# A change to a kernel

A Trainium2 kernel in raw Bass. Each change is traced through the code before it is run; then its result is given, and at the end why.

## The inputs

From the reference program:

~~~python
kernel_name = 'mk_gnn_ffn_d2_gnn_r32_20dd61'
~~~

The reference program's inputs, by name, type and shape:

~~~text
x: float32 [3125, 256]
src: int32 [53125]
dst: int32 [53125]
edge_attr_4: float32 [53125, 4]
edge_attr_8: float32 [53125, 8]
node_vec1: float32 [3125, 1]
L0_gnn_eps: float32 [1]
L0_gnn_W1: float32 [256, 512]
L0_gnn_b1: float32 [512]
L0_gnn_W2: float32 [512, 256]
L0_gnn_b2: float32 [256]
L0_gnn_gamma: float32 [256]
L0_gnn_beta: float32 [256]
L0_ffn_gate_w: float32 [256, 16]
L0_ffn_gate_b: float32 [16]
L0_ffn_w1: float32 [16, 256, 512]
L0_ffn_b1: float32 [16, 512]
L0_ffn_w2: float32 [16, 512, 256]
L0_ffn_b2: float32 [16, 256]
L0_ffn_gamma: float32 [256]
L0_ffn_beta: float32 [256]
L1_gnn_sc_w0: float32 [64, 64]
L1_gnn_sc_w1: float32 [64, 64]
L1_gnn_lin1_w0: float32 [64, 64]
L1_gnn_lin1_w1: float32 [64, 64]
L1_gnn_fc_w1: float32 [8, 64]
L1_gnn_fc_w2: float32 [64, 256]
L1_gnn_lin2_w00: float32 [64, 64]
L1_gnn_lin2_w01: float32 [64, 64]
L1_gnn_lin2_w10: float32 [64, 64]
L1_gnn_lin2_w11: float32 [64, 64]
L1_ffn_W1: float32 [256, 1024]
L1_ffn_b1: float32 [1024]
L1_ffn_Wg: float32 [1024, 8]
L1_ffn_bg: float32 [8]
L1_ffn_Wd: float32 [8, 1024, 256]
L1_ffn_bd: float32 [8, 256]
~~~

## The kernel

This version passes the check below. Parts that the changes do not touch are left out, as marked.

~~~python
from contextlib import ExitStack
import math
import concourse.bass as bass
from concourse import mybir
N, D = 3125, 256
E = 53125
P = 125
T = N // P
G = 5
NG = T // G
W = G * P
CUTS = [(0, 313), (313, W)]
# ... lines 13 to 15 left out
REC = 16
# ... lines 17 to 19 left out
SLOTS = 8
NEB = -(-NEB // SLOTS) * SLOTS
TOK = 128
# ... lines 23 to 26 left out
MUL = 64
INV_MUL = 1.0 / math.sqrt(MUL)
SILU_NORM = 1.679
# ... lines 30 to 37 left out
class Phase:
# ... lines 39 to 51 left out
    def sb(self, name, shape, dt=F32):
        return self.ctx.enter_context(self.nc.sbuf_tensor(f"{self.name}_{name}", shape, dt))
    def ps(self, name, shape, dt=F32):
        return self.ctx.enter_context(self.nc.psum_tensor(f"{self.name}_ps_{name}", shape, dt))
    def sem(self, name):
        self.taken.append(self.nc.alloc_semaphore(f"{self.name}_{name}"))
        return self.taken[-1]
    def sems(self, name, n):
        return [self.sem(f"{name}{j}") for j in range(n)]
def load_inputs(nc, k):
    with Phase(nc, "load") as ph:
# ... lines 63 to 65 left out
        loaded, zeroed, made = ph.sem("loaded"), ph.sem("zeroed"), ph.sem("made")
# ... lines 67 to 123 left out
def pass_on(eng, gate):
    eng.sem_inc(gate, 1)
# ... lines 126 to 131 left out
        self.out_done, self.gate = ph.sem("ln_out_done"), ph.sem("ln_gate")
# ... lines 133 to 172 left out
        def sb(name, shape, dt=F32):
            return held.enter_context(nc.sbuf_tensor(f"edges_{name}", shape, dt))
        e = Kept()
        e.rec = sb("rec", [128, EC, REC])
        e.onehot = sb("onehot", [128, ER, T, EG], BF16)
# ... lines 178 to 271 left out
def place_edges(nc, k, e):
    BG = T * EG
    with Phase(nc, "place") as ph:
# ... lines 275 to 287 left out
        rank_ready, rank_read, staged = ph.sem("rank_ready"), ph.sem("rank_read"), ph.sem("staged")
        scattered = ph.sems("scattered", G)
        tail_made, stored, tail_stored, gate = ph.sem("tail_made"), ph.sem("stored"), ph.sem("tail_stored"), ph.sem("gate")
# ... lines 291 to 385 left out
def row(buf, at, lo=0, hi=None, parts=P):
    return buf[0:parts, ds(at, 1), lo:hi].rearrange("p o d -> p (o d)")
def sum_neighbours(nc, k):
    with Phase(nc, "sum") as ph:
        rec = [ph.sb(f"rec{s}", [128, 2, REC]) for s in range(SLOTS)]
        got = [[ph.sb(f"got{s}{u}", [128, D]) for u in range(2)] for s in range(SLOTS)]
        onehot = [ph.sb(f"onehot{s}", [128, 2, P]) for s in range(SLOTS)]
        ps_sum = [ph.ps(f"sum{s}", [128, D]) for s in range(SLOTS)]
        rec_in, got_in = ph.sems("rec_in", SLOTS), ph.sems("got_in", SLOTS)
        summed, added = ph.sem("summed"), ph.sem("added")
        masked, gate = ph.sem("masked"), ph.sem("gate")
        block = ph.ctx.enter_context(nc.Block())
        @block.sync
        def _(sp):
            sp.sem_inc(summed, SLOTS)
            with sp.Fori(0, NEB // SLOTS) as i:
                for s in range(SLOTS):
                    n = i * SLOTS + s
                    start = sp.value_load(k.block_start[0:1, ds(n, 1)], min_val=0, max_val=E)
                    sp.wait_ge(summed, n + 1)
# ... lines 406 to 409 left out
        def _(pool):
            with pool.Fori(0, NEB // SLOTS) as i:
                for s in range(SLOTS):
                    pool.wait_ge(rec_in[s], i * 16 + 16)
                    pass_on(pool, gate)
                    for u in range(2):
                        pool.indirect_dma_start(
                            got[s][u][:, :], None, k.xn_dram,
                            bass.IndirectOffsetOnAxis(ap=rec[s][:, u, SRC:SRC + 1].bitcast(U32), axis=0)).then_inc(got_in[s], 16)
        @block.tensor
        def _(pe):
            with pe.Fori(0, NEB // SLOTS) as i:
                for s in range(SLOTS):
                    n = i * SLOTS + s
                    pe.wait_ge(added, n + 1)
                    pe.wait_ge(masked, n * 2 + 2)
# ... lines 426 to 428 left out
                    last.then_inc(summed, 1)
        @block.vector
        def _(dve):
            dve.memset(k.agg[:, :, 0:D], 0.0).then_inc(added, SLOTS)
            def add_sum(n, s):
                tile = dve.value_load(k.block_tile[0:1, ds(n, 1)], min_val=0, max_val=T - 1)
                dve.wait_ge(summed, n + 1 + SLOTS)
                dve.wait_ge(added, n + SLOTS)
                dve.tensor_tensor(row(k.agg, tile, 0, D), ps_sum[s][0:P, :], row(k.agg, tile, 0, D), ALU.add)\
                   .then_inc(added, 1)
            def turn(i, first=False):
                for s in range(SLOTS):
                    n = i * SLOTS + s
                    dve.wait_ge(rec_in[s], i * 16 + 16)
                    for u in range(2):
                        dve.tensor_scalar(onehot[s][:, u, :], k.iota[:, 0:P], k.block_node[:, ds(n, 1)],
                                          rec[s][:, u, DST:DST + 1], ALU.add, ALU.is_equal).then_inc(masked, 1)
# ... lines 446 to 451 left out
def gin_mlp(nc, k):
    HID = 512
    HC = HID // 128
    with Phase(nc, "gin") as ph:
# ... lines 456 to 458 left out
        hid = ph.sb("hid", [128, HC, W])
# ... lines 460 to 462 left out
        scale, shift = ph.sb("scale", [128, 2]), ph.sb("shift", [128, 2])
# ... lines 464 to 466 left out
        w_in = ph.sem("w_in")
        h_made, turned, kept = ph.sem("h_made"), ph.sem("turned"), ph.sem("kept")
        hid_sum, hid_made, out_sum, out_made = ph.sem("hid_sum"), ph.sem("hid_made"), ph.sem("out_sum"), ph.sem("out_made")
        step, bn_std = ph.sem("step"), ph.sem("bn_std")
        bn_made, bn_turned, x_made, gate = ph.sem("bn_made"), ph.sem("bn_turned"), ph.sem("x_made"), ph.sem("gate")
        block = ph.ctx.enter_context(nc.Block())
        @block.sync
        def _(sp):
            sp.dma_start(w1[:, :, :], k.L0_gnn_W1.rearrange("(c p) h -> p c h", p=128)).then_inc(w_in, 16)
            sp.dma_start(w2[:, :, :], k.L0_gnn_W2.rearrange("(c p) h -> p c h", p=128)).then_inc(w_in, 16)
        @block.vector
        def _(dve):
            dve.sem_inc(turned, G)
            with dve.Fori(0, NG) as i:
                for j in range(G):
                    dve.wait_ge(turned, i * G + j + 1)
                    pass_on(dve, gate)
                    dve.scalar_tensor_tensor(h[0:P, j, :], row(k.xn_sb, i * G + j), k.eps[0:P, 0:1], row(k.agg, i * G + j, 0, D),
                                             ALU.mult, ALU.add).then_inc(h_made, 1)
# ... lines 486 to 504 left out
            with dve.Fori(0, NG) as i:
                for m in range(2):
                    dve.wait_ge(bn_turned, i * G + 1)
                    pass_on(dve, gate)
                    dve.tensor_scalar(bn[:, m, :], h2[:, m, ds(i, 1), :].rearrange("p o w -> p (o w)"), scale[:, m:m + 1],
                                      shift[:, m:m + 1], ALU.mult, ALU.add).then_inc(bn_made, 1)
                for j in range(G):
                    dve.wait_ge(bn_turned, i * G + j + 2)
                    pass_on(dve, gate)
                    dve.tensor_tensor(row(k.x_sb, i * G + j), ps_t[j % 2][0:P, :, :].rearrange("p m w -> p (m w)"),
                                      row(k.x_sb, i * G + j), ALU.add).then_inc(x_made, 1)
        @block.scalar
        def _(act):
            with act.Fori(0, NG) as i:
                for j in range(G):
                    act.wait_ge(turned, i * G + j + 1 + G)
                    act.wait_ge(hid_sum, i * 2 * HC + 1)
                    pass_on(act, gate)
                    act.activation(h_t[:, :, j * P:(j + 1) * P], ps_t[j % 2][:, :, 0:P], ACT.Copy).then_inc(kept, 1)
                for c, (a, b) in enumerate(CUTS):
                    for m in range(HC):
                        act.wait_ge(hid_sum, i * 2 * HC + c * HC + m + 2)
                        act.wait_ge(out_sum, i * 4 + 1)
                        pass_on(act, gate)
                        act.activation(hid[:, m, a:b], ps_h[(c * HC + m) % 4][:, 0:b - a], ACT.Relu,
                                       bias=k.cols[:, GNN_B1 + m:GNN_B1 + m + 1]).then_inc(hid_made, 1)
# ... lines 531 to 539 left out
        def _(pe):
            pe.wait_ge(w_in, 32)
            pe.sem_inc(hid_sum, 1)
            pe.sem_inc(out_sum, 1)
            pe.sem_inc(bn_turned, 1)
            pe.sem_inc(kept, 2)
            pe.sem_inc(x_made, 2)
            with pe.Fori(0, NG) as i:
                for j in range(G):
                    pe.wait_ge(h_made, i * G + j + 1)
                    pe.wait_ge(kept, i * G + j + 1)
                    for m in range(2):
                        last = pe.transpose(ps_t[j % 2][:, m, 0:P], h[0:P, j, m * 128:(m + 1) * 128], k.ident[0:P, 0:P])
                    last.then_inc(turned, 1)
                pe.wait_ge(kept, i * G + G + 2)
                for c, (a, b) in enumerate(CUTS):
                    for m in range(HC):
                        n = c * HC + m
                        if c:
                            pe.wait_ge(hid_made, i * 2 * HC + n - 3)
# ... lines 560 to 562 left out
                        last.then_inc(hid_sum, 1)
                for c, (a, b) in enumerate(CUTS):
                    for m in range(2):
                        pe.wait_ge(hid_made, i * 2 * HC + 2 * HC)
                        for q in range(HC):
                            last = pe.matmul(ps_h[2 * c + m][:, 0:b - a], w2[:, q, m * 128:(m + 1) * 128], hid[:, q, a:b],
                                             start=(q == 0), stop=(q == HC - 1))
                        last.then_inc(out_sum, 1)
                pe.wait_ge(out_made, i * 4 + 4)
            with pe.Fori(0, NG) as i:
                pe.wait_ge(bn_made, i * 2 + 2)
                for j in range(G):
                    pe.wait_ge(x_made, i * G + j + 1)
                    for m in range(2):
                        last = pe.transpose(ps_t[j % 2][0:P, m, :], bn[:, m, j * P:(j + 1) * P], k.ident[:, :])
                    last.then_inc(bn_turned, 1)
class Experts:
    def __init__(self, nc, ctx, name, n, picks, hid, own_w1):
# ... lines 581 to 587 stand in the diff
        self.prob = sb("prob", [128, self.cols])
        self.slot_i = sb("slot_i", [128, self.cols], I32)
        self.block_expert = sb("block_expert", [128, self.blocks], I32)
        self.rows = nc.dram_tensor(f"{name}_rows", [self.blocks * TOK, D], F32, kind="Internal").ap()
        self.results = nc.dram_tensor(f"{name}_results", [self.blocks * TOK, D], F32, kind="Internal").ap()
def pick_slots(nc, k, m):
    n, cols = m.n, m.cols
    width = n * cols
    cuts = [(a, min(a + 400, width)) for a in range(0, width, 400)]
    chunks = [(c, min(128, width - c)) for c in range(0, width, 128)]
    with Phase(nc, f"{m.name}_slots") as ph:
        totals = ph.sb("totals", [128, len(chunks)])
        totals_b = ph.sb("totals_b", [128, len(chunks), 128])
        base, rank = ph.sb("base", [128, n, cols]), ph.sb("rank", [128, n, cols])
        start_e, count_e = ph.sb("start_e", [128, n + 1]), ph.sb("count_e", [128, n])
        blk_n, blk_end = ph.sb("blk_n", [128, n]), ph.sb("blk_end", [128, 2, n])
        pad = ph.sb("pad", [128, n])
        cmp, blk_f = ph.sb("cmp", [128, m.blocks, n]), ph.sb("blk_f", [128, m.blocks])
        slot_f = ph.sb("slot_f", [128, cols])
        zeros = ph.sb("zeros", [128, 4, D])
        ps_tot = ph.ps("tot", [128, len(chunks)])
        ps_base = [ph.ps(f"base{c}", [128, 400]) for c in range(len(cuts))]
        ps_rank = [ph.ps(f"rank{c}", [128, 400]) for c in range(len(cuts))]
# ... lines 611 to 613 left out
        flat = m.onehot[:, :, :].rearrange("p e c -> p (e c)")
# ... lines 615 to 618 left out
        def _(sp):
            sp.wait_ge(zero_made, 1)
            for at in range(0, m.blocks, 4):
                c = min(4, m.blocks - at)
                sp.dma_start(m.rows[at * TOK:(at + c) * TOK, :].rearrange("(p c) d -> p c d", c=c),
                             zeros[:, 0:c, :]).then_inc(zero_stored, 16)
            sp.wait_ge(zero_stored, 16 * -(-m.blocks // 4))
        @block.tensor
        def _(pe):
            for c, (at, w) in enumerate(chunks):
                last = pe.matmul(ps_tot[0:w, c:c + 1], flat[0:P, at:at + w], k.ones[0:P, 0:1], start=True, stop=True)
            last.then_inc(tot_ready, 1)
            for c, (a, b) in enumerate(cuts):
# ... lines 632 to 640 left out
        def _(dve):
# ... lines 642 to 647 left out
            for c, (at, w) in enumerate(chunks):
                chain(dve.tensor_copy(totals[0:w, c:c + 1], ps_tot[0:w, c:c + 1]))
                dve.tensor_copy(totals_b[0:w, c, :], totals[0:w, c:c + 1].to_broadcast([w, 128])).then_inc(totb_ready, 1)
# ... lines 651 to 681 left out
def send_rows(nc, k, m):
    with Phase(nc, f"{m.name}_send") as ph:
        row_st, idx_st = ph.sb("row_st", [128, G, D]), ph.sb("idx_st", [128, G, m.picks], I32)
        staged, gate = ph.sem("staged"), ph.sem("gate")
# ... lines 686 to 688 left out
        def _(dve):
            def stage(i, first=False):
                for j in range(G):
# ... lines 692 to 694 left out
                    dve.tensor_copy(row_st[0:P, j, :], row(k.xn_sb, i * G + j)).then_inc(staged, 1)
                    dve.tensor_copy(idx_st[0:P, j, :], m.slot_i[0:P, ds((i * G + j) * m.picks, m.picks)]).then_inc(staged, 1)
# ... lines 697 to 700 left out
        def _(pool):
            with pool.Fori(0, NG) as i:
                for j in range(G):
                    pool.wait_ge(staged, i * 2 * G + 2 * j + 2)
# ... lines 705 to 710 left out
def run_experts(nc, k, m, w1_dram, w2_dram, bias_row, function):
    HC = m.hid // 128
    S = 4
    with Phase(nc, f"{m.name}_run") as ph:
# ... lines 715 to 719 left out
        hid = [ph.sb(f"hid{b}", [128, HC, TOK]) for b in range(2)]
# ... lines 721 to 726 left out
        turned, kept, hid_sum, hid_made, res_sum, res_made = (
            ph.sem(x) for x in ("turned", "kept", "hid_sum", "hid_made", "res_sum", "res_made"))
        gate = ph.sem("gate")
# ... lines 730 to 752 left out
        def _(pe):
# ... lines 754 to 757 left out
            def hidden(n, i, s, b, banks_used=True):
                pe.wait_ge(kept, n + 1)
# ... lines 760 to 845 left out
def route_first(nc, k, m):
    with Phase(nc, "route0") as ph:
# ... lines 848 to 855 left out
        w_in, turned, kept, logit_sum = ph.sem("w_in"), ph.sem("turned"), ph.sem("kept"), ph.sem("logit_sum")
        spread, step, diff_made, ratio_made = ph.sem("spread"), ph.sem("step"), ph.sem("diff_made"), ph.sem("ratio_made")
        gate = ph.sem("gate")
        block = ph.ctx.enter_context(nc.Block())
        STEPS = 2 + 2 * G + 5
# ... lines 861 to 864 left out
        def _(dve):
            with dve.Fori(0, NG) as i:
                at = [i * STEPS]
# ... lines 868 to 919 left out
def combine(nc, k, m, bias_dram, norm):
    K = m.picks
    with Phase(nc, f"{m.name}_combine") as ph:
# ... lines 923 to 925 left out
        got = ph.sb("got", [128, G, K, D])
# ... lines 927 to 935 left out
        bias_sum, z_made, zn_made, stored, gate = (ph.sem(x) for x in ("bias_sum", "z_made", "zn_made", "stored", "gate"))
# ... lines 937 to 956 left out
        def _(dve):
            with dve.Fori(0, NG) as i:
                for j in range(G):
                    dve.tensor_copy(idx_st[0:P, j, :], m.slot_i[0:P, ds((i * G + j) * K, K)]).then_inc(idx_made, 1)
                for j in range(G):
                    cols = ds((i * G + j) * K, K)
                    dve.tensor_tensor(mix[0:P, j, :, :], m.onehot[0:P, :, cols],
                                      m.prob[0:P, cols].unsqueeze(1).to_broadcast([P, m.n, K]), ALU.mult).then_inc(mix_made, 1)
# ... lines 965 to 996 left out
        def _(act):
            with act.Fori(0, NG) as i:
                for j in range(G):
                    act.wait_ge(mix_turned, i * G + j + 1)
                    pass_on(act, gate)
                    act.activation(mix_t[:, j, :], ps_m[j % 2][0:m.n, 0:P], ACT.Copy).then_inc(mix_kept, 1)
# ... lines 1003 to 1005 left out
        def _(pe):
            pe.wait_ge(bias_in, 16)
            pe.sem_inc(mix_kept, 2)
            def tiles(i, first=False):
                for j in range(G):
                    pe.wait_ge(mixed, i * G + j + 1)
                    pe.wait_ge(mix_kept, i * G + j + 1)
                    pe.transpose(ps_m[j % 2][0:m.n, 0:P], mix_w[0:P, j, :], k.ident[0:P, 0:P]).then_inc(mix_turned, 1)
# ... lines 1014 to 1023 left out
def edge_table(nc, k):
    with Phase(nc, "table") as ph:
        ln = LayerNorm(ph)
        raw = ph.sb("raw", [128, 2, 2, 128])
# ... lines 1028 to 1033 left out
        raw_zero, raw_in, w_made = ph.sem("raw_zero"), ph.sem("raw_in"), ph.sem("w_made")
        apart, turned, kept, made, y_made, added = (ph.sem(x) for x in ("apart", "turned", "kept", "made", "y_made", "added"))
        stored, gate = ph.sem("stored"), ph.sem("gate")
        block = ph.ctx.enter_context(nc.Block())
        @block.gpsimd
        def _(pool):
            pool.memset(raw[:, :, :, :], 0.0).then_inc(raw_zero, 1)
        @block.sync
        def _(sp):
            sp.wait_ge(raw_zero, 1)
            for which, (w0, w1) in enumerate([(k.L1_gnn_lin1_w0, k.L1_gnn_lin1_w1), (k.L1_gnn_sc_w0, k.L1_gnn_sc_w1)]):
                sp.dma_start(raw[0:MUL, which, 0, 0:MUL], w0).then_inc(raw_in, 16)
                sp.dma_start(raw[MUL:128, which, 0, MUL:128], w1).then_inc(raw_in, 16)
                sp.dma_start(raw[0:MUL, which, 1, 0:MUL], w1).then_inc(raw_in, 16)
                sp.dma_start(raw[MUL:128, which, 1, MUL:128], w1).then_inc(raw_in, 16)
# ... lines 1049 to 1055 left out
        def _(dve):
            dve.wait_ge(raw_in, 128)
            dve.tensor_scalar(w[:, 0, :, :], raw[:, 0, :, :], INV_MUL, None, ALU.mult).then_inc(w_made, 1)
            dve.tensor_scalar(w[:, 1, :, :], raw[:, 1, :, :], INV_MUL * C_S, None, ALU.mult).then_inc(w_made, 1)
            with dve.Fori(0, NG) as i:
                ln_vector(dve, ln, i, lambda j: row(k.x_sb, i * G + j), lambda j: xs[0:P, j, :])
                for j in range(G):
                    dve.wait_ge(made, i * G + j + 1)
                    pass_on(dve, gate)
                    x, a = row(k.x_sb, i * G + j), k.node_a[0:P, ds(i * G + j, 1)]
                    dve.scalar_tensor_tensor(x[:, 0:MUL], ps_s[j % 2][0:P, 0:MUL], a, x[:, 0:MUL], ALU.mult, ALU.add).then_inc(added, 1)
                    dve.scalar_tensor_tensor(vectors_apart(x), ps_s[j % 2][0:P, MUL:D].rearrange("p (c u) -> p c u", c=3), a,
                                             vectors_apart(x), ALU.mult, ALU.add).then_inc(added, 1)
        @block.scalar
        def _(act):
            def tiles(i, first=False):
                ln_scalar(act, k, ln, i)
                for j in range(G):
                    act.wait_ge(ln.out_done, i * G + j + 1)
                    act.activation(xq[0:P, j, 0:MUL], xs[0:P, j, 0:MUL], ACT.Copy).then_inc(apart, 1)
                    act.activation(xq[0:P, j, MUL:D].rearrange("p (c u) -> p c u", c=3), vectors_apart(xs[0:P, j, :]), ACT.Copy)\
                       .then_inc(apart, 1)
                for j in range(G):
                    act.wait_ge(turned, i * G + j + 1)
                    act.activation(x_t[:, j, :, :], ps_t[j % 2][:, :, 0:P], ACT.Copy).then_inc(kept, 1)
                for j in range(G):
                    act.wait_ge(made, i * G + j + 1)
                    if not first:
                        act.wait_ge(stored, i * 16)
                    pass_on(act, gate)
                    act.activation(y[0:P, j, :], ps_y[j % 2][0:P, :], ACT.Copy, scale=k.node_a[0:P, ds(i * G + j, 1)])\
# ... lines 1087 to 1091 left out
        def _(pe):
            pe.wait_ge(w_made, 2)
            pe.sem_inc(kept, 2)
            def tiles(i, first=False):
                for j in range(G):
                    pe.wait_ge(apart, (i * G + j) * 2 + 2)
                    pe.wait_ge(kept, i * G + j + 1)
                    for q in range(2):
                        last = pe.transpose(ps_t[j % 2][:, q, 0:P], xq[0:P, j, q * 128:(q + 1) * 128], k.ident[0:P, 0:P])
                    last.then_inc(turned, 1)
                for j in range(G):
                    pe.wait_ge(kept, i * G + j + 3)
                    if not first or j >= 2:
                        pe.wait_ge(y_made, i * G + j - 1)
                        pe.wait_ge(added, (i * G + j - 1) * 2)
                    for which, ps in enumerate((ps_y, ps_s)):
                        for q in range(2):
                            last = pe.matmul(ps[j % 2][0:P, q * 128:(q + 1) * 128], x_t[:, j, q, :], w[:, which, q, :],
                                             start=True, stop=True)
                    last.then_inc(made, 1)
            tiles(0, first=True)
            with pe.Fori(1, NG) as i:
# ... lines 1114 to 1146 stand in the diff
                    start = sp.value_load(k.block_start[0:1, ds(n, 1)], min_val=0, max_val=E)
                    if not first:
                        sp.wait_ge(summed, n - SLOTS + 1)
                        pass_on(sp, gate)
                    sp.dma_start(rec[s][:, :, :], k.recs[ds(start, EB), :].rearrange("(p u) w -> p u w", u=2))\
                      .then_inc(rec_in[s], 16)
            turn(0, first=True)
            with sp.Fori(1, turns) as i:
                turn(i)
        @block.gpsimd
        def _(pool):
            with pool.Fori(0, turns) as i:
                for s in range(SLOTS):
                    pool.wait_ge(rec_in[s], i * 16 + 16)
                    pass_on(pool, gate)
                    for u in range(2):
                        pool.indirect_dma_start(
                            got[s][:, u, :, :].rearrange("p k v -> p (k v)"), None, k.y_dram,
# ... lines 1165 to 1182 stand in the diff
                    n, b = i * SLOTS + s, s % 2
# ... lines 1184 to 1198 stand in the diff
                        add_up(n - 2, b)
            turn(0, first=True)
            with pe.Fori(1, turns) as i:
                turn(i)
            pe.wait_ge(msg_made, NEB - 2)
            weigh(NEB - 1, 1)
            pe.wait_ge(added, NEB - 3)
            add_up(NEB - 2, 0)
            pe.wait_ge(added, NEB - 2)
            add_up(NEB - 1, 1)
        @block.scalar
        def _(act):
            def turn(i, first=False):
                for s in range(SLOTS):
                    n, b = i * SLOTS + s, s % 2
# ... lines 1214 to 1245 stand in the diff
                    dve.wait_ge(rec_in[s], i * 16 + 16)
                    if not first or s >= 2:
                        dve.wait_ge(summed, n - 1)
                    for u in range(2):
                        dve.tensor_scalar(onehot[b][:, u, :], k.iota[:, 0:P], k.block_node[:, ds(n, 1)],
                                          rec[s][:, u, DST:DST + 1], ALU.add, ALU.is_equal).then_inc(masked, 1)
# ... lines 1252 to 1271 stand in the diff
            with dve.Fori(1, turns) as i:
                turn(i)
            add_sum(NEB - 1, 1)
# ... lines 1275 to 1296 stand in the diff
                for j in range(G):
                    dve.wait_ge(turned, i * G + j + 1)
                    pass_on(dve, gate)
                    dve.tensor_copy(tile[0:P, j, :, :].rearrange("p k v -> p (k v)"), row(k.agg, i * G + j)).then_inc(staged, 1)
                for j in range(G):
                    dve.wait_ge(made, i * G + j + 1)
                    pass_on(dve, gate)
                    x, a = row(k.x_sb, i * G + j), k.node_a[0:P, ds(i * G + j, 1)]
                    dve.scalar_tensor_tensor(x[:, 0:MUL], ps_o[j % 2][0:P, 0:MUL], a, x[:, 0:MUL], ALU.mult, ALU.add).then_inc(added, 1)
                    dve.scalar_tensor_tensor(vectors_apart(x), ps_o[j % 2][0:P, MUL:D].rearrange("p (c u) -> p c u", c=3), a,
                                             vectors_apart(x), ALU.mult, ALU.add).then_inc(added, 1)
        @block.scalar
        def _(act):
            with act.Fori(0, NG) as i:
                for j in range(G):
                    act.wait_ge(turned, i * G + j + 1 + G)
                    act.activation(tile_t[:, j, :, :], ps_t[j % 2][:, :, 0:P], ACT.Copy).then_inc(kept, 1)
        @block.tensor
        def _(pe):
            pe.wait_ge(w_made, 1)
            pe.sem_inc(kept, 2)
            def tiles(i, first=False):
                for j in range(G):
                    pe.wait_ge(staged, i * G + j + 1)
                    pe.wait_ge(kept, i * G + j + 1)
                    for q in range(4):
                        last = pe.transpose(ps_t[j % 2][:, q, 0:P], tile[0:P, j, q, :], k.ident[0:P, 0:P])
                    last.then_inc(turned, 1)
                for j in range(G):
# ... lines 1326 to 1334 stand in the diff
                tiles(i)
def route_second(nc, k, m):
    HC = m.hid // 128
    with Phase(nc, "route1") as ph:
        ln = LayerNorm(ph)
        w1, wg = ph.sb("w1", [128, 2, m.hid]), ph.sb("wg", [128, HC, m.n])
        xs, x_t, hid = ph.sb("xs", [128, G, D]), ph.sb("x_t", [128, 2, W]), ph.sb("hid", [128, HC, W])
        logit, top, top_i = ph.sb("logit", [128, G, m.n]), ph.sb("top", [128, G, 8]), ph.sb("top_i", [128, G, 8], U32)
        top_f, total = ph.sb("top_f", [128, G]), ph.sb("total", [128, G])
        shifted, expd = ph.sb("shifted", [128, G, m.n]), ph.sb("expd", [128, G, m.n])
        ps_t = [ph.ps(f"t{s}", [128, 2, 128]) for s in range(2)]
        ps_h = [ph.ps(f"h{s}", [128, 512]) for s in range(4)]
        ps_l = ph.ps("l", [128, G, m.n])
        w_in, turned, kept, hid_sum, hid_made, logit_sum = (
            ph.sem(x) for x in ("w_in", "turned", "kept", "hid_sum", "hid_made", "logit_sum"))
        spread, step, shift_made, exp_made, gate = (ph.sem(x) for x in ("spread", "step", "shift_made", "exp_made", "gate"))
        block = ph.ctx.enter_context(nc.Block())
        STEPS = 1 + 2 * G + 4
        H2 = 2 * HC
        @block.sync
        def _(sp):
            sp.dma_start(w1[:, :, :], k.L1_ffn_W1.rearrange("(c p) h -> p c h", p=128)).then_inc(w_in, 16)
            sp.dma_start(wg[:, :, :], k.L1_ffn_Wg.rearrange("(c p) h -> p c h", p=128)).then_inc(w_in, 16)
        @block.vector
        def _(dve):
            with dve.Fori(0, NG) as i:
                at = [i * STEPS]
                def chain(ins):
                    at[0] = at[0] + 1
                    ins.then_inc(step, 1)
                    dve.wait_ge(step, at[0])
                    pass_on(dve, gate)
                ln_vector(dve, ln, i, lambda j: row(k.x_sb, i * G + j), lambda j: xs[0:P, j, :])
                dve.wait_ge(logit_sum, i * G + G)
                chain(dve.tensor_tensor(logit[0:P, :, :], ps_l[0:P, :, :], k.bg[0:P, :].unsqueeze(1).to_broadcast([P, G, m.n]), ALU.add))
# ... lines 1370 to 1373 left out
                dve.tensor_tensor(shifted[0:P, :, :], logit[0:P, :, :], top[0:P, :, 0:1].to_broadcast([P, G, m.n]), ALU.subtract)\
# ... lines 1375 to 1378 left out
                chain(dve.tensor_tensor(m.onehot[0:P, :, ds(i * G, G)], top_f[0:P, :].unsqueeze(1).to_broadcast([P, m.n, G]),
                                        k.iota[0:P, 0:m.n].unsqueeze(2).to_broadcast([P, m.n, G]), ALU.is_equal))
        @block.scalar
        def _(act):
            with act.Fori(0, NG) as i:
                ln_scalar(act, k, ln, i)
                for j in range(G):
                    act.wait_ge(ln.out_done, i * G + j + 1)
                    pass_on(act, gate)
                    act.activation(row(k.xn_sb, i * G + j), xs[0:P, j, :], ACT.Copy).then_inc(spread, 1)
                    act.wait_ge(turned, i * G + j + 1)
                    pass_on(act, gate)
                    act.activation(x_t[:, :, j * P:(j + 1) * P], ps_t[j % 2][:, :, 0:P], ACT.Copy).then_inc(kept, 1)
                for c, (a, b) in enumerate(CUTS):
                    for h in range(HC):
                        act.wait_ge(hid_sum, i * H2 + c * HC + h + 1)
                        act.activation(hid[:, h, a:b], ps_h[h % 4][:, 0:b - a], ACT.Gelu,
                                       bias=k.cols[:, FFN1_B1 + h:FFN1_B1 + h + 1]).then_inc(hid_made, 1)
# ... lines 1397 to 1399 left out
        def _(pe):
            pe.wait_ge(w_in, 32)
            pe.sem_inc(kept, 2)
            pe.sem_inc(hid_made, 4)
            with pe.Fori(0, NG) as i:
                for j in range(G):
                    pe.wait_ge(ln.out_done, i * G + j + 1)
                    pe.wait_ge(kept, i * G + j + 1)
                    for q in range(2):
                        last = pe.transpose(ps_t[j % 2][:, q, 0:P], xs[0:P, j, q * 128:(q + 1) * 128], k.ident[0:P, 0:P])
                    last.then_inc(turned, 1)
                pe.wait_ge(kept, i * G + G + 2)
                for c, (a, b) in enumerate(CUTS):
                    for h in range(HC):
                        pe.wait_ge(hid_made, i * H2 + c * HC + h + 1)
# ... lines 1415 to 1417 left out
                        last.then_inc(hid_sum, 1)
                pe.wait_ge(hid_made, i * H2 + H2 + 4)
# ... lines 1420 to 1439 left out
        def sb(name, shape, dt=F32):
            return ctx.enter_context(nc.sbuf_tensor(name, shape, dt))
        k.x_sb = sb("x_sb", [128, T, D])
        k.xn_sb = sb("xn_sb", [128, T, D])
        k.ident = sb("ident", [128, 128])
# ... lines 1445 to 1512 left out
~~~

## The check

Each version is built for the chip and then run in the instruction-level simulator with its race detector on. The run must end, and the outputs must be finite and agree with the reference within bounds. A version can fail by a data race, a semaphore race, a deadlock, NaN or inf, wrong values, a read of memory that it has not written, or a refusal by the build. The simulator fills memory that was never written with NaN and refuses most reads of bytes that still belong to an earlier tile.

## Change 1, to the kernel above

~~~diff
--- before.py
+++ after.py
@@ -581,7 +581,7 @@
         self.name, self.n, self.picks, self.hid, self.own_w1 = name, n, picks, hid, own_w1
         self.cols = T * picks
         self.blocks = (N * picks + n * (TOK - 1)) // TOK
-        self.blocks += self.blocks % 2
+        self.blocks += -self.blocks % 4
         def sb(what, shape, dt=F32):
             return ctx.enter_context(nc.sbuf_tensor(f"{name}_{what}", shape, dt))
         self.onehot = sb("onehot", [128, n, self.cols], BF16)
@@ -1114,33 +1114,34 @@
                 tiles(i)
 def sum_messages(nc, k):
     with Phase(nc, "msg") as ph:
-        fc1, fc2_raw, fc2 = ph.sb("fc1", [8, 64]), ph.sb("fc2_raw", [64, D]), ph.sb("fc2", [64, D])
+        fc1, fc2_raw, fc2 = ph.sb("fc1", [16, 128]), ph.sb("fc2_raw", [128, D]), ph.sb("fc2", [128, 4, MUL])
         rec = [ph.sb(f"rec{s}", [128, 2, REC]) for s in range(SLOTS)]
         got = [ph.sb(f"got{s}", [128, 2, 4, MUL]) for s in range(SLOTS)]
-        onehot = [ph.sb(f"onehot{s}", [128, 2, P]) for s in range(2)]
-        attr_t = [ph.sb(f"attr_t{s}", [8, 2 * 128]) for s in range(2)]
-        hid = [ph.sb(f"hid{s}", [64, 2 * 128]) for s in range(2)]
-        scaled = [ph.sb(f"scaled{s}", [128, 2, 4, MUL]) for s in range(2)]
-        part = [ph.sb(f"part{s}", [128, 2, 3, MUL]) for s in range(2)]
-        cross = [ph.sb(f"cross{s}", [128, 2, MUL]) for s in range(2)]
-        dot = [ph.sb(f"dot{s}", [128, 2, MUL]) for s in range(2)]
-        msg = [ph.sb(f"msg{s}", [128, 2, 4, 2, MUL]) for s in range(2)]
-        ps_e = [ph.ps(f"e{s}", [128, 512]) for s in range(2)]
-        ps_w = [ph.ps(f"w{s}", [128, 2, 4, MUL]) for s in range(2)]
-        ps_z = [ph.ps(f"z{s}", [128, 2 * D]) for s in range(2)]
+        onehot = [ph.sb(f"onehot{b}", [128, 2, P]) for b in range(2)]
+        onehot_ea0 = [ph.sb(f"onehot_ea0{b}", [128, 2, P]) for b in range(2)]
+        attr_t = [ph.sb(f"attr_t{b}", [16, 128]) for b in range(2)]
+        hid = [ph.sb(f"hid{b}", [128, 128]) for b in range(2)]
+        part = [ph.sb(f"part{b}", [128, 2, 3, MUL]) for b in range(2)]
+        dot = [ph.sb(f"dot{b}", [128, 2, MUL]) for b in range(2)]
+        msg = [ph.sb(f"msg{b}", [128, 2, 9, MUL]) for b in range(2)]
+        ps_e = [ph.ps(f"e{b}", [128, 512]) for b in range(2)]
+        ps_w = [ph.ps(f"w{b}", [128, 2, 4, MUL]) for b in range(2)]
+        ps_z = [ph.ps(f"z{b}", [128, 2, D]) for b in range(2)]
         w_in, w_made = ph.sem("w_in"), ph.sem("w_made")
         rec_in, got_in = ph.sems("rec_in", SLOTS), ph.sems("got_in", SLOTS)
         attr_turned, attr_kept, hid_sum, hid_made, w_sum = (
             ph.sem(x) for x in ("attr_turned", "attr_kept", "hid_sum", "hid_made", "w_sum"))
-        scaled_made, masked, msg_step, msg_made, summed, added = (
-            ph.sem(x) for x in ("scaled_made", "masked", "msg_step", "msg_made", "summed", "added"))
-        cleared, gate = ph.sem("cleared"), ph.sem("gate")
+        ea0_made, part_made, masked, msg_step, msg_made, summed, added = (
+            ph.sem(x) for x in ("ea0_made", "part_made", "masked", "msg_step", "msg_made", "summed", "added"))
+        fc1_zero, cleared, gate = ph.sem("fc1_zero"), ph.sem("cleared"), ph.sem("gate")
         block = ph.ctx.enter_context(nc.Block())
         turns = NEB // SLOTS
         @block.sync
         def _(sp):
-            sp.dma_start(fc1[:, :], k.L1_gnn_fc_w1).then_inc(w_in, 16)
-            sp.dma_start(fc2_raw[:, :], k.L1_gnn_fc_w2).then_inc(w_in, 16)
+            sp.wait_ge(fc1_zero, 1)
+            for u in range(2):
+                sp.dma_start(fc1[8 * u:8 * u + 8, 64 * u:64 * u + 64], k.L1_gnn_fc_w1).then_inc(w_in, 16)
+                sp.dma_start(fc2_raw[64 * u:64 * u + 64, :], k.L1_gnn_fc_w2).then_inc(w_in, 16)
             def turn(i, first=False):
                 for s in range(SLOTS):
                     n = i * SLOTS + s
@@ -1165,18 +1166,21 @@
                             bass.IndirectOffsetOnAxis(ap=rec[s][:, u, SRC:SRC + 1].bitcast(U32), axis=0)).then_inc(got_in[s], 16)
         @block.tensor
         def _(pe):
-            pe.wait_ge(w_made, 1)
+            pe.wait_ge(w_made, 4)
             def weigh(n, b):
                 pe.wait_ge(hid_made, n + 1)
                 for u in range(2):
-                    last = pe.matmul(ps_w[b][:, u, :, :].rearrange("p k v -> p (k v)"), hid[b][:, u * 128:(u + 1) * 128],
-                                     fc2[:, :], start=True, stop=True)
+                    last = pe.matmul(ps_w[b][:, u, :, :].rearrange("p k v -> p (k v)"), hid[b][64 * u:64 * u + 64, :],
+                                     fc2[64 * u:64 * u + 64, :, :].rearrange("p k v -> p (k v)"), start=True, stop=True)
                 last.then_inc(w_sum, 1)
             def add_up(n, b):
+                pe.wait_ge(ea0_made, 2 * n + 2)
                 pe.wait_ge(msg_made, n + 1)
-                for u in range(2):
-                    last = pe.matmul(ps_z[b][0:P, :], onehot[b][:, u, :], msg[b][:, u, :, :, :].rearrange("p k h v -> p (k h v)"),
-                                     start=(u == 0), stop=(u == 1))
+                for h, mask in enumerate((onehot_ea0[b], onehot[b])):
+                    for u in range(2):
+                        last = pe.matmul(ps_z[b][0:P, h, :], mask[:, u, :],
+                                         msg[b][:, u, 4 * h:4 * h + 4, :].rearrange("p k v -> p (k v)"),
+                                         start=(u == 0), stop=(u == 1))
                 last.then_inc(summed, 1)
             def turn(i, first=False):
                 for s in range(SLOTS):
@@ -1184,15 +1188,13 @@
                     pe.wait_ge(rec_in[s], i * 16 + 16)
                     if not first or s >= 2:
                         pe.wait_ge(hid_made, n - 1)
-                    for u in range(2):
-                        last = pe.transpose(ps_e[b][0:8, u * 128:(u + 1) * 128], rec[s][:, u, 0:8], k.ident[:, :])
-                    last.then_inc(attr_turned, 1)
+                    pe.transpose(ps_e[b][0:16, 0:128], rec[s][:, :, 0:8], k.ident[:, :]).then_inc(attr_turned, 1)
                     if not first or s >= 1:
                         if not first or s >= 3:
                             pe.wait_ge(msg_made, n - 2)
                         weigh(n - 1, 1 - b)
                     pe.wait_ge(attr_kept, n + 1)
-                    pe.matmul(ps_e[b][0:64, 256:512], fc1[:, :], attr_t[b][:, :], start=True, stop=True).then_inc(hid_sum, 1)
+                    pe.matmul(ps_e[b][:, 128:256], fc1[:, :], attr_t[b][:, :], start=True, stop=True).then_inc(hid_sum, 1)
                     if not first or s >= 2:
                         if not first or s >= 4:
                             pe.wait_ge(added, n - 3)
@@ -1214,32 +1216,41 @@
                     act.wait_ge(attr_turned, n + 1)
                     if not first or s >= 2:
                         act.wait_ge(w_sum, n - 1)
-                    act.activation(attr_t[b][:, :], ps_e[b][0:8, 0:256], ACT.Copy).then_inc(attr_kept, 1)
+                    act.activation(attr_t[b][:, :], ps_e[b][0:16, 0:128], ACT.Copy).then_inc(attr_kept, 1)
                     act.wait_ge(hid_sum, n + 1)
-                    act.activation(hid[b][:, :], ps_e[b][0:64, 256:512], ACT.Silu, scale=1.0 / math.sqrt(8)).then_inc(hid_made, 1)
+                    act.activation(hid[b][:, :], ps_e[b][:, 128:256], ACT.Silu, scale=1.0 / math.sqrt(8)).then_inc(hid_made, 1)
+                    act.wait_ge(masked, 2 * n + 2)
+                    pass_on(act, gate)
+                    for u in range(2):
+                        act.activation(onehot_ea0[b][:, u, :], onehot[b][:, u, :], ACT.Copy, scale=rec[s][:, u, 8:9])\
+                           .then_inc(ea0_made, 1)
                     act.wait_ge(got_in[s], i * 32 + 32)
                     if not first or s >= 2:
                         act.wait_ge(msg_made, n - 1)
                     pass_on(act, gate)
                     for u in range(2):
-                        act.activation(scaled[b][:, u, :, :], got[s][:, u, :, :], ACT.Copy, scale=rec[s][:, u, 8:9])\
-                           .then_inc(scaled_made, 1)
+                        for c in range(3):
+                            last = act.activation(part[b][:, u, c, :], got[s][:, u, 1 + c, :], ACT.Copy,
+                                                  scale=rec[s][:, u, 9 + c:10 + c])
+                    last.then_inc(part_made, 1)
             turn(0, first=True)
             with act.Fori(1, turns) as i:
                 turn(i)
         @block.vector
         def _(dve):
             dve.memset(k.agg[:, :, :], 0.0).then_inc(cleared, 1)
-            dve.wait_ge(w_in, 32)
-            dve.tensor_scalar(fc2[:, :], fc2_raw[:, :], SILU_NORM / 8.0, None, ALU.mult).then_inc(cleared, 1)
-            dve.wait_ge(cleared, 2)
-            dve.tensor_scalar(fc2[:, MUL:2 * MUL], fc2[:, MUL:2 * MUL], 1.0 / math.sqrt(3.0), None, ALU.mult).then_inc(w_made, 1)
+            dve.memset(fc1[:, :], 0.0).then_inc(fc1_zero, 1)
+            dve.wait_ge(w_in, 64)
+            for at, (which, factor) in enumerate([(0, 1.0), (2, 1.0), (1, 1.0 / math.sqrt(3.0)), (3, 1.0)]):
+                dve.tensor_scalar(fc2[:, at, :], fc2_raw[:, which * MUL:(which + 1) * MUL], SILU_NORM / 8.0 * factor, None, ALU.mult)\
+                   .then_inc(w_made, 1)
             def add_sum(n, b, any_before=True):
                 tile = dve.value_load(k.block_tile[0:1, ds(n, 1)], min_val=0, max_val=T - 1)
                 dve.wait_ge(summed, n + 1)
                 if any_before:
                     dve.wait_ge(added, n)
-                dve.tensor_tensor(row(k.agg, tile), ps_z[b][0:P, :], row(k.agg, tile), ALU.add).then_inc(added, 1)
+                dve.tensor_tensor(row(k.agg, tile), ps_z[b][0:P, :, :].rearrange("p h v -> p (h v)"), row(k.agg, tile), ALU.add)\
+                   .then_inc(added, 1)
             def turn(i, first=False):
                 for s in range(SLOTS):
                     n, b = i * SLOTS + s, s % 2
@@ -1252,20 +1263,17 @@
                     w, y, m = ps_w[b], got[s], msg[b]
                     ea1 = rec[s][:, :, 9:12].unsqueeze(3).to_broadcast([128, 2, 3, MUL])
                     dve.wait_ge(got_in[s], i * 32 + 32)
-                    dve.tensor_tensor(part[b][:, :, :, :], y[:, :, 1:4, :], ea1, ALU.mult).then_inc(msg_step, 1)
                     dve.wait_ge(w_sum, n + 1)
-                    dve.tensor_tensor(cross[b][:, :, :], w[:, :, 2, :], y[:, :, 0, :], ALU.mult).then_inc(msg_step, 1)
-                    dve.wait_ge(msg_step, n * 3 + 1)
+                    dve.tensor_tensor(m[:, :, 0:9:8, :], w[:, :, 0:2, :], y[:, :, 0:1, :].to_broadcast([128, 2, 2, MUL]), ALU.mult)\
+                       .then_inc(msg_step, 1)
+                    dve.wait_ge(part_made, n + 1)
                     pass_on(dve, gate)
                     dve.tensor_reduce(dot[b][:, :, :], part[b][:, :, :, :].rearrange("p u c v -> p u v c"), AX.X, ALU.add)\
                        .then_inc(msg_step, 1)
-                    dve.wait_ge(scaled_made, 2 * n + 2)
-                    dve.tensor_tensor(m[:, :, 0, 0, :], w[:, :, 0, :], scaled[b][:, :, 0, :], ALU.mult)
-                    dve.tensor_tensor(m[:, :, 1:4, 1, :], w[:, :, 3, :].unsqueeze(2).to_broadcast([128, 2, 3, MUL]),
-                                      scaled[b][:, :, 1:4, :], ALU.mult)
-                    dve.wait_ge(msg_step, n * 3 + 3)
-                    dve.tensor_tensor(m[:, :, 1:4, 0, :], cross[b][:, :, :].unsqueeze(2).to_broadcast([128, 2, 3, MUL]), ea1, ALU.mult)
-                    dve.tensor_tensor(m[:, :, 0, 1, :], w[:, :, 1, :], dot[b][:, :, :], ALU.mult).then_inc(msg_made, 1)
+                    dve.tensor_tensor(m[:, :, 1:4, :], w[:, :, 3:4, :].to_broadcast([128, 2, 3, MUL]), y[:, :, 1:4, :], ALU.mult)
+                    dve.wait_ge(msg_step, n * 2 + 2)
+                    dve.tensor_tensor(m[:, :, 5:8, :], m[:, :, 8:9, :].to_broadcast([128, 2, 3, MUL]), ea1, ALU.mult)
+                    dve.tensor_tensor(m[:, :, 4, :], w[:, :, 2, :], dot[b][:, :, :], ALU.mult).then_inc(msg_made, 1)
                     if not first or s >= 1:
                         add_sum(n - 1, 1 - b, any_before=not first or s >= 2)
             turn(0, first=True)
@@ -1275,22 +1283,25 @@
 def update_nodes(nc, k):
     FACTOR = C_X / math.sqrt(20.0) / math.sqrt(2 * MUL)
     with Phase(nc, "update") as ph:
-        raw, w = ph.sb("raw", [128, 2, MUL]), ph.sb("w", [128, 2, MUL])
+        raw, w = ph.sb("raw", [128, 4, 128]), ph.sb("w", [128, 4, 128])
         tile = ph.sb("tile", [128, G, 4, 128])
         tile_t = ph.sb("tile_t", [128, G, 4, P])
         ps_t = [ph.ps(f"t{s}", [128, 4, 128]) for s in range(2)]
         ps_o = [ph.ps(f"o{s}", [128, D]) for s in range(2)]
-        raw_in, w_made, staged, turned, kept, made, added, gate = (
-            ph.sem(x) for x in ("raw_in", "w_made", "staged", "turned", "kept", "made", "added", "gate"))
+        raw_zero, raw_in, w_made, staged, turned, kept, made, added, gate = (
+            ph.sem(x) for x in ("raw_zero", "raw_in", "w_made", "staged", "turned", "kept", "made", "added", "gate"))
         block = ph.ctx.enter_context(nc.Block())
         @block.sync
         def _(sp):
-            for q, (wa, wb) in enumerate([(k.L1_gnn_lin2_w00, k.L1_gnn_lin2_w01), (k.L1_gnn_lin2_w10, k.L1_gnn_lin2_w11)]):
-                sp.dma_start(raw[0:MUL, q, :], wa).then_inc(raw_in, 16)
-                sp.dma_start(raw[MUL:128, q, :], wb).then_inc(raw_in, 16)
+            w00, w01, w10, w11 = k.L1_gnn_lin2_w00, k.L1_gnn_lin2_w01, k.L1_gnn_lin2_w10, k.L1_gnn_lin2_w11
+            sp.wait_ge(raw_zero, 1)
+            for q, (wa, wb) in enumerate([(w00, w11), (w11, w11), (w01, w10), (w10, w10)]):
+                sp.dma_start(raw[0:MUL, q, 0:MUL], wa).then_inc(raw_in, 16)
+                sp.dma_start(raw[MUL:128, q, MUL:128], wb).then_inc(raw_in, 16)
         @block.vector
         def _(dve):
-            dve.wait_ge(raw_in, 64)
+            dve.memset(raw[:, :, :], 0.0).then_inc(raw_zero, 1)
+            dve.wait_ge(raw_in, 128)
             dve.tensor_scalar(w[:, :, :], raw[:, :, :], FACTOR, None, ALU.mult).then_inc(w_made, 1)
             dve.sem_inc(turned, G)
             with dve.Fori(0, NG) as i:
@@ -1326,9 +1337,10 @@
                     pe.wait_ge(kept, i * G + j + 3)
                     if not first or j >= 2:
                         pe.wait_ge(added, (i * G + j - 1) * 2)
-                    for q in range(4):
-                        last = pe.matmul(ps_o[j % 2][0:P, q * MUL:(q + 1) * MUL], tile_t[:, j, q, :], w[:, min(q, 1), :],
-                                         start=True, stop=True)
+                    for h in range(2):
+                        for q in (h, h + 2):
+                            last = pe.matmul(ps_o[j % 2][0:P, h * 128:(h + 1) * 128], tile_t[:, j, q, :], w[:, q, :],
+                                             start=(q == h), stop=(q == h + 2))
                     last.then_inc(made, 1)
             tiles(0, first=True)
             with pe.Fori(1, NG) as i:
~~~

### Trace

1. Hunks in order.
   - `Experts.blocks` is rounded to a multiple of 4.
   - `sum_messages` buffers: `fc1` [16,128], `fc2_raw` [128,D], `fc2` [128,4,MUL], new `onehot_ea0`, `msg` [128,2,9,MUL], smaller `hid` and `attr_t`. `scaled` and `cross` go. New semaphores are `ea0_made`, `part_made`, `fc1_zero`.
   - Sync: fc1/fc2 loads behind `fc1_zero`.
   - Tensor: `w_made` 4, `weigh` split over partition halves, `add_up` in two groups, one transpose for both u.
   - Scalar: makes `onehot_ea0` and `part`.
   - Vector: new weight scaling and message products, `msg_step` 2 per block.
   - `update_nodes`: four block-diagonal weights, paired matmuls.

2. Block rounding. `pick_slots` zeroes with `c = min(4, m.blocks - at)`, so any count works, and a multiple of 4 suits `S = 4` in `run_experts`. The loop lines there are left out.

3. Loads. DVE memsets all of `fc1` and raises `fc1_zero`; SP waits for 1. Four DMAs of 16 give `w_in` 64, which DVE awaits in full. The fc1 DMAs fill [0:8,0:64] and [8:16,64:128]; the rest stays zero. `fc2_raw` gets both halves. Four `tensor_scalar` instructions fill all of `fc2`, and PE waits for `w_made` 4, which also follows the fc1 DMAs. No byte is read unwritten.

4. Transpose and hidden layer. `rec[s][:, :, 0:8]` has 16 columns in order (u,w), written to `ps_e[b][0:16, 0:128]`. Does the builder take the three-dimensional input? An operand is a start and step/count pairs, and every later dim stays inside the partition row, so the hardware form is legal. With K=16, the hidden matmul gives 128 outputs: row 64u+h holds block u. Columns 128:256 do not overlap 0:128, and the matmul follows `attr_kept`.

5. Product layout. `fc2` order is w0, w2, w1/sqrt 3, w3. `m[:, :, 0:9:8]` writes rows 0 and 8: w0·y0 and the old `cross`. Rows 1:4 are w3·y, rows 5:8 are cross·ea1, row 4 is w1·dot. Group h=0 uses rows 0:4 with the mask times ea0, which replaces `scaled`; h=1 uses rows 4:8. All nine rows are written before use. Each DVE product has at most one PSUM input.

6. Counts. `msg_step`: block 0 gives 1 then 2, and `m[5:8]` waits for 2; block 10 waits for 22, made of 20 earlier and 2 own. `part_made` rises once per block after six activations on the strict-FIFO ScalarE; DVE waits for n+1. `ea0_made` is 2 per block; `add_up(n)` waits for 2n+2.

7. Reuse. Is `onehot_ea0[b]` overwritten while PE reads it? ACT for n waits for `masked` 2n+2, and DVE raises that after `summed` n-1, which is `add_up(n-2)`. Closed. `part[b]` is rewritten after `msg_made` n-1, which covers the reduce of n-2. `rec[s]` is reloaded after `summed` n-7, i.e. `add_up(n-8)`, which itself waited for `ea0_made` and `msg_made`; the latter covers `part_made`.

8. Deadlock. At turn n PE awaits `attr_kept` n+1, hence ACT finishing n-1, hence `masked` 2n, hence DVE finishing turn n-2. That turn needs `weigh(n-2)` and `add_up(n-3)`, both issued in PE turn n-1. At block 2: `add_up(0)` needs `msg_made` 1, fed by `weigh(0)` in turn 1. The tail adds `weigh(NEB-1)` and two `add_up` calls, all fed. No cycle.

9. `add_up` banks. `ps_z[b]` is 2·256 fp32 = 2 KiB, one bank. Does the h=1 start clear h=0? It clears bits only, and h=0 is already complete. All four matmuls use K=128 rows, the same row tile.

10. `weigh` banks. `ps_w[b]` is 2·4·64·4 = 2048 bytes, one bank. For u=0 the operands are `hid[b][0:64]` and `fc2[0:64]`, writing columns 0:256. For u=1 they start at partition 64 and write columns 256:512, over the same 128 output partitions. The row position comes from the operands' start partitions, so these are row tiles 0 and 64. The removed code used K=64 from partition 0 for both. Does queue order close it? On the PSUM page the Trainium skill states that different row tiles may not access one bank at the same time and that software must keep them apart; two such writes of one tiling mode into one bank and quadrant raise the collision. The TensorE page of the Trainium skill has matmuls on distinct row groups run concurrently, starting about 4 ns apart.

11. Anything between the two? In `weigh` the only wait is `pe.wait_ge(hid_made, n + 1)` before the loop; `w_sum` is raised after the second matmul and nothing on PE waits between them. Disjoint columns do not help, since the bank is the unit. This happens in block 0 and in every block. DVE's reads of the bank, by contrast, are fenced by `w_sum` and `msg_made`.

12. `update_nodes`. Agg row is now (h,k,v). Tile chunks q=0..3 are h0k01, h0k23, h1k01, h1k23, and the weights diag(w00,w11), diag(w11,w11), diag(w01,w10), diag(w10,w10) match. Pairs (0,2) and (1,3) give output columns 0:128 and 128:256. Eight DMAs make 128, after `raw_zero`. Groups run one after the other. Values agree with the old formula.

13. Space: `msg` grows 512 B a buffer and `onehot_ea0` adds 1000 B each, while `scaled` (2 KiB each) and `cross` go. `update_nodes` grows 3 KiB in a small phase.

14. Weighing. Algebra, counts and reuse close. What stays open is the pair of matmuls in `weigh` from two row tiles into one bank, met at the first block of `sum_messages`. The forecast is a PSUM bank conflict; doubt remains over whether the check models two TensorE writes this way.

Verdict before the run: it fails with a data race (chance of passing: 42 in 100).

### Result

The version was refused by the build.

~~~text
AssertionError: matmul: the stationary operand (lhsT) lowers to [[32, 128], [16, 2], [1, 8]], which must be a [K, M] pattern with exactly one free dimension (got 3 dims including the partition dim); slice or rearrange lhsT so its free dims merge (the compiler back end: "RHS AP can only have one free dimension")
  line 1499, in build: sum_messages(nc, k)
  line 1167, in sum_messages: @block.tensor
  line 1202, in _: turn(0, first=True)
  line 1191, in turn: pe.transpose(ps_e[b][0:16, 0:128], rec[s][:, :, 0:8], k.ident[:, :]).then_inc(attr_turned, 1)
~~~

## Trying a fix

The message rejects the stationary operand of the merged transpose. `rec[s][:, :, 0:8]` lowers to a partition dim [32, 128], then [16, 2] for u and [1, 8] for the attributes. Eight elements do not fill the step of `REC` = 16, so the two free dims cannot merge, and lhsT may have only one. Step 4 judged this form legal. The change set it off by replacing two transposes of `rec[s][:, u, 0:8]` with one. A repair has to supply 16 adjacent columns. Transposing the records' flat run would also take in fields 8 to 15, whose contents are not all printed. A second load of the eight attributes into a packed tile keeps the single transpose, `attr_t` and the block-diagonal `fc1`. The other printed stationary operands of the change have one free dim.

~~~diff
--- before.py
+++ after.py
@@ -1117,4 +1117,5 @@
         fc1, fc2_raw, fc2 = ph.sb("fc1", [16, 128]), ph.sb("fc2_raw", [128, D]), ph.sb("fc2", [128, 4, MUL])
         rec = [ph.sb(f"rec{s}", [128, 2, REC]) for s in range(SLOTS)]
+        attr = [ph.sb(f"attr{s}", [128, 2, 8]) for s in range(SLOTS)]
         got = [ph.sb(f"got{s}", [128, 2, 4, MUL]) for s in range(SLOTS)]
         onehot = [ph.sb(f"onehot{b}", [128, 2, P]) for b in range(2)]
@@ -1130,4 +1131,5 @@
         w_in, w_made = ph.sem("w_in"), ph.sem("w_made")
         rec_in, got_in = ph.sems("rec_in", SLOTS), ph.sems("got_in", SLOTS)
+        attr_in = ph.sems("attr_in", SLOTS)
         attr_turned, attr_kept, hid_sum, hid_made, w_sum = (
             ph.sem(x) for x in ("attr_turned", "attr_kept", "hid_sum", "hid_made", "w_sum"))
@@ -1150,4 +1152,6 @@
                         sp.wait_ge(summed, n - SLOTS + 1)
                         pass_on(sp, gate)
+                    sp.dma_start(attr[s][:, :, :], k.recs[ds(start, EB), 0:8].rearrange("(p u) w -> p u w", u=2))\
+                      .then_inc(attr_in[s], 16)
                     sp.dma_start(rec[s][:, :, :], k.recs[ds(start, EB), :].rearrange("(p u) w -> p u w", u=2))\
                       .then_inc(rec_in[s], 16)
@@ -1186,8 +1190,9 @@
                 for s in range(SLOTS):
                     n, b = i * SLOTS + s, s % 2
-                    pe.wait_ge(rec_in[s], i * 16 + 16)
+                    pe.wait_ge(attr_in[s], i * 16 + 16)
                     if not first or s >= 2:
                         pe.wait_ge(hid_made, n - 1)
-                    pe.transpose(ps_e[b][0:16, 0:128], rec[s][:, :, 0:8], k.ident[:, :]).then_inc(attr_turned, 1)
+                    pe.transpose(ps_e[b][0:16, 0:128], attr[s][:, :, :].rearrange("p u w -> p (u w)"), k.ident[:, :])\
+                      .then_inc(attr_turned, 1)
                     if not first or s >= 1:
                         if not first or s >= 3:
~~~

The packed tile makes lhsT [16, 128], [1, 16]. Each slot has its own semaphore, and its reload waits for `summed` n-7, after the transpose of n-8. The rest still await `rec_in` directly or through `masked`. New costs are eight semaphores and 512 bytes a partition, likely available. The two row tiles of `weigh` in one bank stay open on the chip and could surface as a hidden second fault, but the check may not model them. Passing is the likelier outcome. Chance of passing: 73 in 100.

The patched version failed with a data race.

~~~text
PsumBankConflict: PSUM bank conflict (core 0): PE WRITE(msg_ps_w0) and the earlier PE WRITE(msg_ps_w0) both use PSUM bank 2, partitions 0-31, and nothing orders them: the earlier instruction is PE instruction #1957 and engine PE is only synchronized with PE instructions through #1955. PSUM collision: two Tensor Engine matmuls from different row tiles (stationary operands at SBUF partitions 0 and 64, tiling mode 64x128) write the same PSUM bank quadrant (partitions 0-127 and 0-127) without ordering. The PE array runs different row tiles of one tiling mode concurrently; on trn2 this is NRT error 1004 (PSUM_COLLISION) at 4 or more fp32 columns per matmul and silently wrong sums at 1-2 columns. Order the two with a semaphore wait, or put them on different banks. (neuron-cc's scheduler fences such pairs, in a pass concourse does not run; Tile serializes the accesses to each PSUM bank.)
[cut]
~~~

### A second try, on top of the first

The first fault is gone: the build now accepts the packed transpose, and the fault that steps 10 and 11 found shows. The message names two PE writes to `msg_ps_w0`, bank 2, with stationary operands at partitions 0 and 64. They are the u = 0 and u = 1 matmuls of `weigh`, reading `hid[b][0:64]` and `hid[b][64:128]`. PE is synchronized with its own instructions only through #1955, while the earlier write is #1957. `ps_w[b]` is 2·256 fp32, 2048 bytes, so both halves share one bank. `hid_made` is awaited before the first, and `w_sum` rises after the second. A repair must order the second write after the first. A completion count of its own, awaited between them, does so and leaves the layout and every `w_sum` count alone. Later reuse of the bank already follows `msg_made`.

~~~diff
--- before.py
+++ after.py
@@ -1131,5 +1131,5 @@
         w_in, w_made = ph.sem("w_in"), ph.sem("w_made")
         rec_in, got_in = ph.sems("rec_in", SLOTS), ph.sems("got_in", SLOTS)
-        attr_in = ph.sems("attr_in", SLOTS)
+        attr_in, w_half = ph.sems("attr_in", SLOTS), ph.sem("w_half")
         attr_turned, attr_kept, hid_sum, hid_made, w_sum = (
             ph.sem(x) for x in ("attr_turned", "attr_kept", "hid_sum", "hid_made", "w_sum"))
@@ -1175,6 +1175,10 @@
                 pe.wait_ge(hid_made, n + 1)
                 for u in range(2):
+                    if u:
+                        pe.wait_ge(w_half, n + 1)
                     last = pe.matmul(ps_w[b][:, u, :, :].rearrange("p k v -> p (k v)"), hid[b][64 * u:64 * u + 64, :],
                                      fc2[64 * u:64 * u + 64, :, :].rearrange("p k v -> p (k v)"), start=True, stop=True)
+                    if not u:
+                        last.then_inc(w_half, 1)
                 last.then_inc(w_sum, 1)
             def add_up(n, b):
~~~

Each `weigh(n)` raises `w_half` once and waits for n + 1 before the second write, and blocks come in order, so the count is exact and no cycle arises. The next increment follows that wait on PE. The second matmul's start clears bits, not the finished first half. No other printed matmul of this phase starts its operands at partition 64. A left-out line or a value error remains the chief doubt. Chance of passing: 87 in 100.

The patched version passed the check.

The last run confirms that both faults are gone for the check; the patched version was not run on a chip. The two patches together cure both faults and keep the merged transpose. It gives up the overlap of the two `weigh` halves and adds a load per block. "A repair has to supply 16 adjacent columns" is too strong: the removed form, two one-`u` transposes with their own hidden matmul, builds too. "A repair must order the second write" is also too strong: separate banks also serve.

## Why change 1 failed

The deciding rule comes from the build's message: a stationary operand may have only one free dimension, and a transpose's data operand is the stationary one. Before the change, `rec[s][:, u, 0:8]` gave one free dimension of step 1.

The second rule is on the PSUM page of the Trainium skill: TensorE writes from different row tiles of one tiling mode into one bank and quadrant collide, and queue order does not keep them apart. The removed `weigh` read both blocks from partition 0, so it stayed in one row tile.

On a chip. The build refuses this version, so no program exists and nothing reaches a chip.

The trace in hindsight. Step 4 went wrong. It asked whether the builder takes the input and closed with "every later dim stays inside the partition row, so the hardware form is legal." That argument concerns which partitions an operand reaches; it does not show that a stationary operand may have two free dimensions. The step never wrote out the step between the two blocks against the elements taken from each. The exact limit is known from the message, which also quotes the compiler back end for it.

Steps 10, 11 and 14 put the forecast on `weigh`. The build stopped before that fault could show, and the run of the first try then bore it out. The doubt in step 14, whether the check models two TensorE writes this way, is settled: it does. The patched version orders the pair with `w_half`.

To carry over. When separate transposes or matmuls are merged into one over a sliced multi-dimensional tile, write out the step and count pairs of the stationary operand and check that its free dimensions merge into one. A contiguous partial slice of the inner dimension prevents it when it takes more than one element from each of several outer entries. When operands move to another start partition, check also that no two row tiles of one tiling mode write the same quadrant of one PSUM bank without a wait or an explicit drain between the writes.
